# A change to a kernel

A Trainium2 kernel in raw Bass. Each change is traced through the code before it is run; then its result is given, and at the end why.

## The inputs

From the reference program:

~~~python
kernel_name = 'mk_adj_preln_d1_adj_r2_66b612'
~~~

The reference program's inputs, by name, type and shape:

~~~text
x: float32 [8, 1024, 128]
adj: float32 [8, 1024, 1024]
nodemask: int32 [8, 1024]
L0_gnn_Wr1: float32 [128, 128]
L0_gnn_Wx1: float32 [128, 128]
L0_gnn_b1: float32 [128]
L0_gnn_g1: float32 [128]
L0_gnn_be1: float32 [128]
L0_gnn_Wr2: float32 [128, 128]
L0_gnn_Wx2: float32 [128, 128]
L0_gnn_b2: float32 [128]
L0_gnn_g2: float32 [128]
L0_gnn_be2: float32 [128]
L0_gnn_Wr3: float32 [128, 128]
L0_gnn_Wx3: float32 [128, 128]
L0_gnn_b3: float32 [128]
L0_gnn_g3: float32 [128]
L0_gnn_be3: float32 [128]
L0_gnn_Wl: float32 [384, 128]
L0_gnn_bl: float32 [128]
~~~

## The kernel

This version passes the check below. Parts that the changes do not touch are left out, as marked.

~~~python
from contextlib import ExitStack
import concourse.bass as bass
from concourse import mybir
F32, BF16, F16 = mybir.dt.float32, mybir.dt.bfloat16, mybir.dt.float16
F8, I32 = mybir.dt.float8e4, mybir.dt.int32
ALU, ACT, AX = mybir.AluOpType, mybir.ActivationFunctionType, mybir.AxisListType
P = 128
NB, N, D = 8, 1024, 128
NT = N // P
LAYERS = 3
BANK = 512
EDGE = 2048.0
SHIFT = 1024.0
NEVER = 4096.0
FAR = 9000.0
ALL = 1000.0
ROUND = 1.5 * 2.0 ** 23
SWEEPS = [3, 6, 6, 5, 4, 4, 5, 6]
STEPS = 9
GAP, FEW, HALF, SOME, CODE, PARITY, SMALL, HIT, EVEN = range(1, STEPS + 1)
SLOTS = 4
RING = 3
WZ = 3 * P + 1
ZROW = WZ + 1
BN_EPS, LN_EPS, NORM_EPS = 1e-5, 1e-5, 1e-12
def pieces(lo, hi):
    cuts = [lo] + [c for c in range(BANK, N, BANK) if lo < c < hi] + [hi]
    return list(zip(cuts[:-1], cuts[1:]))
def order():
    tasks = [("C", 0, b) for b in range(NB)]
    for i in range(NT):
        jobs = []
        if i:
# ... lines 34 to 57 left out
TASKS = order()
USES = [u for kind, i, b in TASKS if kind in "CPVDXH"
        for u in ((("L", i, b), ("M", i, b)) if kind == "D" and i else
                  (("L", i, b),) if kind == "D" else ((kind, i, b),))]
SLOT = {use: n % RING for n, use in enumerate(USES)}
BEFORE = {use: USES[n - RING] if n >= RING else None for n, use in enumerate(USES)}
def count(use):
    kind, i, b = use
    return (i - (kind == "M")) * NB + b + 1
def sweep_number(i, k):
    return sum(SWEEPS[:i]) + i + k
def build(nc, x, adj, nodemask, wr, wx, bias, gain, shift, wl, bl, out):
    with ExitStack() as ctx:
        def sb(name, shape, dt):
            return ctx.enter_context(nc.sbuf_tensor(name, shape, dt))
        def pb(name, shape, dt=F32):
            return ctx.enter_context(nc.psum_tensor(name, shape, dt))
        def sem(name):
            return ctx.enter_context(nc.semaphore(name))
        graph = sb("graph", [P, NT, NB, N], F8)
        codes = sb("codes", [P, 2 * NB * N], F16)
        ranks = codes[:, :].rearrange("p (q b m) -> p q b m", q=2, b=NB)
        ysum = codes[:, :].bitcast(F32).rearrange("p (b t d) -> p b t d", b=NB, t=NT)
        rT = sb("rT", [P, NB, N], F32)
        arena = sb("arena", [P, (SLOTS + 9) * N], F32)
        taken = [0]
        def cut(words, dt=F32):
            taken[0] += words
            piece = arena[:, taken[0] - words:taken[0]]
            return piece if dt == F32 else piece.bitcast(dt)
        stage = cut(SLOTS * N).rearrange("p (s j c) -> p s j c", s=SLOTS, j=NT)
        hit_rows = cut(4 * N, BF16).rearrange("p (k q m) -> p k q m", k=4, q=2)
        low_codes = cut(N, F16).rearrange("p (q m) -> p q m", q=2)
        diag_codes = cut(N, F16).rearrange("p (q m b) -> p q m b", q=2, b=NB)
        hit = cut(N // 2, BF16).rearrange("p (m b) -> p m b", b=NB)
        last_edge = cut(N // 2, BF16).rearrange("p (m b) -> p m b", b=NB)
        diag_low = cut(N, BF16).rearrange("p (q b c) -> p q b c", q=2, b=NB)
        diag_up = cut(N, BF16).rearrange("p (q b c) -> p q b c", q=2, b=NB)
        taken[0] = 0
        zo = cut(4 * N).rearrange("p (q t c) -> p q t c", q=2, t=NT)
        parts = cut(NT * ZROW, BF16).rearrange("p (q t c) -> p q t c", q=2, t=NT)
        rest = cut(N).rearrange("p (t d) -> p t d", t=NT)
        sage = cut(2 * N).rearrange("p (q t d) -> p q t d", q=2, t=NT)
        squares = cut(N // 2, BF16)
        part_sum = cut(4 * D).rearrange("p (q t d) -> p q t d", q=2, t=2)
        shift_wide = cut(2 * P).rearrange("p (q c) -> p q c", q=2)
        rowconst = cut(2 * D)
        wcur = cut(3 * D)
        wscaled = cut(3 * D)
        xin = sb("xin", [P, 2, NT, D], F32)
        kept_diag = sb("kept_diag", [P, 2, P], BF16)
        stair = sb("stair", [P, N], BF16)
        eye = sb("eye", [P, P], BF16)
        neg_eye = sb("neg_eye", [P, P], BF16)
        off_eye = sb("off_eye", [P, P], F16)
        low_mask = sb("low_mask", [P, P], F32)
        up_mask = sb("up_mask", [P, P], F32)
        eye32 = sb("eye32", [P, P], F32)
        pool_dot = sb("pool_dot", [1, 1], F32)
        ones = sb("ones", [P, 1], BF16)
        zeros = sb("zeros", [P, NB], BF16)
        mask_rows = sb("mask_rows", [NB * NT, P], I32)
        vectors = sb("vectors", [NB * NT + 2 * LAYERS, P], F32)
        columns = sb("columns", [P, NB * NT + 2 * LAYERS], F32)
        mask = columns[:, 0:NB * NT].rearrange("p (b t) -> p b t", b=NB)
        live = sb("live", [P, NB, NT], F32)
        left_right = sb("left_right", [P, 2, NB], F32)
        gap0, few_at, some_at, last_at = (sb(n, [P, NB], F32) for n in
                                          ("gap0", "few_at", "some_at", "last_at"))
        last_code = sb("last_code", [P, NB], F16)
        gap = sb("gap", [P, 2, NB], F32)
# ... lines 129 to 135 left out
        wraw = sb("wraw", [P, LAYERS, 3 * D], F32)
        bias_wide = sb("bias_wide", [P, LAYERS, 2 * D], F32)
        head_const = sb("head_const", [P, D], F32)
        degree = sb("degree", [P, 2, 2], F32)
        norms = sb("norms", [P, 4, NT], F32)
        moments = sb("moments", [P, 2, NB], F32)
        bn = sb("bn", [P, 10], F32)
        affine = sb("affine", [P, 2], F32)
        ring = pb("ring", [P, RING, 2 * BANK])
        counts = pb("counts", [P, BANK])
        spare = pb("spare", [P, BANK])
        removed = counts[:, 0:NB]
        agg_ps = ring[:, 0:2, :].rearrange("p s (k c) -> p s k c", k=2)
        turn_ps = ring[:, 2, :]
        prod_ps = [counts, spare]
        adj_in = [sem(f"adj_in{s}") for s in range(SLOTS)]
        x_in = [sem(f"x_in{s}") for s in range(2)]
        params_in, mask_in = sem("params_in"), sem("mask_in")
        consts_made, rows_ready = sem("consts_made"), sem("rows_ready")
        pool_step, cast_done, diag_codes_ready = sem("pool_step"), sem("cast_done"), sem("diag_codes_ready")
        columns_ps, columns_ready = sem("columns_ps"), sem("columns_ready")
        ps_ready = {k: sem(f"ps_ready_{k}") for k in "CPVLMXH"}
        ps_free = {k: sem(f"ps_free_{k}") for k in "CPVLMXH"}
        removed_ready = sem("removed_ready")
        setup_step, sweep_step = sem("setup_step"), sem("sweep_step")
        final_step, changed_ready, flag_ps, flag_ready = (
            sem(n) for n in ("final_step", "changed_ready", "flag_ps", "flag_ready"))
        more_step = [sem(f"more_step{i}") for i in range(NT)]
        more_removed = [sem(f"more_removed{i}") for i in range(NT)]
        hits_up, hits_low, kept_step = sem("hits_up"), sem("hits_low"), sem("kept_step")
        ln_sum, ln_centred, ln_squared, ln_var, ln_root, ln_scale, ln_done = (
            sem(n) for n in ("ln_sum", "ln_centred", "ln_squared", "ln_var", "ln_root", "ln_scale",
                             "ln_done"))
        prep_step, wide_ready, rowconst_ps = sem("prep_step"), sem("wide_ready"), sem("rowconst_ps")
# ... lines 170 to 183 left out
        def slot(use):
            return ring[:, SLOT[use], :]
        def hits(kind, i, b):
            k = 0 if kind == "U" else 2
            return hit_rows[:, k, b % 2, :], hit_rows[:, k + 1, b % 2, :]
        block = ctx.enter_context(nc.Block())
        @block.sync
        def _(sp):
            sp.dma_start(mask_rows[:, :], nodemask.rearrange("b (t p) -> (b t) p", p=P)).then_inc(mask_in, 16)
            for l in range(LAYERS):
                r = NB * NT + l
                sp.dma_start(vectors[r:r + 1, :], gain[l].unsqueeze(0)).then_inc(params_in, 16)
                sp.dma_start(vectors[r + LAYERS:r + LAYERS + 1, :], shift[l].unsqueeze(0)).then_inc(params_in, 16)
            for n in range(NT * NB):
                i, b = divmod(n, NB)
                if n >= SLOTS:
                    sp.wait_ge(cast_done, n - SLOTS + 1)
                tiles = adj[b, i * P:N, i * P:(i + 1) * P].rearrange("(j p) c -> p j c", p=P)
                sp.dma_start(stage[:, n % SLOTS, 0:NT - i, :], tiles).then_inc(adj_in[n % SLOTS], 16)
                if n in (NB, NB + 1):
                    g = n - NB
                    sp.dma_start(xin[:, g, :, :], x[g].rearrange("(t p) d -> p t d", p=P)).then_inc(x_in[g], 16)
            for l in range(LAYERS):
                for k, w in enumerate((wr, wx, wl)):
                    src = w[l] if k < 2 else wl[l * D:(l + 1) * D, :]
                    sp.dma_start(wraw[:, l, k * D:(k + 1) * D], src).then_inc(params_in, 16)
                sp.dma_start(bias_wide[:, l, D:2 * D], bias[l].unsqueeze(0).broadcast_to([P, D])
                             ).then_inc(params_in, 16)
            sp.dma_start(head_const[:, :], bl.unsqueeze(0).broadcast_to([P, D])).then_inc(params_in, 16)
            for b in range(NB):
                if b < 2:
                    sp.wait_ge(ps_ready["H"], NB)
                else:
                    sp.wait_ge(out_ready, b - 1)
                    sp.wait_ge(stored, 16 * (b - 1))
                sp.dma_start(xin[:, b % 2, :, :], x[b].rearrange("(t p) d -> p t d", p=P)
                             ).then_inc(xout_in[b % 2], 16)
                if b >= 1:
                    sp.wait_ge(out_ready, b)
                    sp.dma_start(out[b - 1].rearrange("(t p) d -> p t d", p=P),
                                 xin[:, (b - 1) % 2, :, :]).then_inc(stored, 16)
            sp.wait_ge(out_ready, NB)
            sp.dma_start(out[NB - 1].rearrange("(t p) d -> p t d", p=P),
                         xin[:, (NB - 1) % 2, :, :]).then_inc(stored, 16)
            sp.wait_ge(stored, 16 * NB)
        @block.gpsimd
        def _(pool):
            made = 0
            for tile, value in ((eye[:, :], 0.0), (neg_eye[:, :], 0.0), (eye32[:, :], 0.0),
# ... lines 233 to 235 left out
                made += 1
                pool.memset(tile, value).then_inc(pool_step, 1)
            pool.wait_ge(pool_step, made)
            def select(tile, op, fill, sign):
                return pool.affine_select(out=tile, in_=tile, compare_op=op, fill=fill, base=0,
                                          pattern=[[sign, P]], channel_multiplier=-sign)
            select(eye[:, :], ALU.not_equal, 1.0, 1).then_inc(consts_made, 1)
            select(neg_eye[:, :], ALU.not_equal, -1.0, 1).then_inc(consts_made, 1)
            select(eye32[:, :], ALU.not_equal, 1.0, 1).then_inc(consts_made, 1)
            select(off_eye[:, :], ALU.not_equal, 0.0, 1).then_inc(consts_made, 1)
            select(low_mask[:, :], ALU.is_ge, 0.0, -1).then_inc(consts_made, 1)
            select(up_mask[:, :], ALU.is_gt, 0.0, 1).then_inc(consts_made, 1)
            select(stair[:, 0:P], ALU.is_ge, 0.0, 1).then_inc(pool_step, 1)
            pool.wait_ge(pool_step, made + 1)
            select(stair[:, 0:P], ALU.not_equal, EDGE, 1).then_inc(consts_made, 1)
            pool.wait_ge(consts_made, 7)
            step = made + 1
            def cast(i, b, step):
                n = i * NB + b
                pool.wait_ge(adj_in[n % SLOTS], 16 * (n // SLOTS + 1))
                diag = stage[:, n % SLOTS, 0, :]
                if i >= 2:
                    pool.wait_ge(ps_ready["P"], (i - 2) * NB + b + 1)
                pool.tensor_tensor(diag_low[:, i % 2, b, :], diag, low_mask[:, :], ALU.mult).then_inc(pool_step, 1)
                pool.tensor_tensor(diag_up[:, i % 2, b, :], diag, up_mask[:, :], ALU.mult).then_inc(pool_step, 1)
                pool.wait_ge(pool_step, step + 2)
                if i + 1 < NT:
                    pool.tensor_copy(graph[:, i + 1:NT, b, i * P:(i + 1) * P],
                                     stage[:, n % SLOTS, 1:NT - i, :], saturate=False).then_inc(cast_done, 1)
                else:
                    pool.memset(pool_dot[:, :], 0.0).then_inc(cast_done, 1)
                return step + 2
            def norm_input(b):
                pool.wait_ge(ln_sum, b + 1)
                xc = xin[:, b % 2, :, :]
                xsq = rT[:, b, :].rearrange("p (t d) -> p t d", t=NT)
                pool.tensor_tensor(xc, xc,
                                   lnm[:, b % 2, :].unsqueeze(2).broadcast_to([P, NT, D]),
                                   ALU.subtract).then_inc(ln_centred, 1)
                pool.wait_ge(ln_centred, b + 1)
                pool.tensor_tensor(xsq, xc, xc, ALU.mult).then_inc(ln_squared, 1)
                pool.wait_ge(ln_scale, b + 1)
                pool.wait_ge(ln_squared, b + 1)
                pool.tensor_tensor(xc, xc,
                                   lnv[:, 2, :].unsqueeze(2).broadcast_to([P, NT, D]),
                                   ALU.mult).then_inc(ln_done, 1)
            for b in range(NB):
                step = cast(0, b, step)
            for b in range(NB):
                step = cast(1, b, step)
            for kind, i, b in TASKS:
                if kind == "C" and b == NB - 1:
                    pool.wait_ge(ps_free["C"], (i + 1) * NB)
                    d = ranks[:, i % 2, :, 0:P]
                    pool.tensor_tensor(d, d, off_eye[:, :].unsqueeze(1).broadcast_to([P, NB, P]),
                                       ALU.mult).then_inc(pool_step, 1)
                    step += 1
                    pool.wait_ge(pool_step, step)
                    if i >= 2:
                        pool.wait_ge(final_step, (i - 1) * 7)
                    pool.tensor_copy(diag_codes[:, i % 2, :, :].rearrange("p m b -> p b m"), d
                                     ).then_inc(diag_codes_ready, 1)
                elif kind == "P" and i + 2 < NT:
                    step = cast(i + 2, b, step)
                elif kind == "H":
                    norm_input(b)
            def split(l, b):
                n = l * NB + b
                pool.wait_ge(top_ready, n + 1)
                pool.tensor_tensor(rest[:, :, :], zo[:, b % 2, :, 0:D], parts[:, b % 2, :, 0:D],
                                   ALU.subtract).then_inc(rest_ready, 1)
                pool.wait_ge(mid_ready, n + 1)
                pool.tensor_tensor(parts[:, b % 2, :, 2 * D:3 * D], rest[:, :, :],
                                   parts[:, b % 2, :, D:2 * D], ALU.subtract).then_inc(low_ready, 1)
                pool.wait_ge(low_ready, n + 1)
            pool.wait_ge(start_step, 1)
            pool.memset(parts[:, :, :, 3 * D:WZ], 1.0).then_inc(pool_step, 1)
            pool.wait_ge(pool_step, step + 1)
            with pool.Fori(0, LAYERS) as l:
                for b in range(NB):
                    split(l, b)
        @block.vector
        def _(dve):
            dve.wait_ge(mask_in, 16)
            dve.tensor_copy(vectors[0:NB * NT, :], mask_rows[:, :]).then_inc(rows_ready, 1)
            dve.wait_ge(columns_ps, 1)
            dve.tensor_copy(columns[:, :], spare[:, 0:NB * NT + 2 * LAYERS]).then_inc(columns_ready, 1)
            dve.wait_ge(columns_ready, 1)
            dve.tensor_scalar(live[:, :, :], mask, 0.0, None, ALU.not_equal).then_inc(columns_ready, 1)
            dve.wait_ge(columns_ready, 2)
            def setup(i):
# ... lines 327 to 333 left out
                dve.tensor_tensor(gap0[:, :], u, l0, ALU.subtract).then_inc(setup_step, 1)
                dve.scalar_tensor_tensor(few_at[:, :], u, FAR - 5.0, alive, ALU.add, ALU.mult).then_inc(setup_step, 1)
                dve.scalar_tensor_tensor(some_at[:, :], u, FAR - 0.5, alive, ALU.add, ALU.mult).then_inc(setup_step, 1)
                dve.tensor_scalar(last_at[:, :], u, -1.0, FAR - SHIFT + 1.0, ALU.mult, ALU.add).then_inc(setup_step, 1)
                dve.tensor_scalar(last_code[:, :], u, SHIFT - 1.0, None, ALU.add).then_inc(setup_step, 1)
                dve.wait_ge(setup_step, n + 6)
                dve.tensor_scalar(gap0[:, :], gap0[:, :], 0.5, 0.25, ALU.mult, ALU.add).then_inc(setup_step, 1)
                dve.tensor_scalar(few_at[:, :], few_at[:, :], -FAR, None, ALU.add).then_inc(setup_step, 1)
                dve.tensor_scalar(some_at[:, :], some_at[:, :], -FAR, None, ALU.add).then_inc(setup_step, 1)
                dve.wait_ge(diag_codes_ready, i + 1)
                dve.tensor_tensor(last_edge[:, :, :], diag_codes[:, i % 2, :, :],
                                  last_code[:, :].unsqueeze(1).broadcast_to([P, P, NB]),
                                  ALU.is_equal).then_inc(setup_step, 1)
                dve.wait_ge(setup_step, n + 10)
            def sweep(i, gap_now, done, at, with_hits):
                dve.scalar_tensor_tensor(gap_now, removed, 0.5, gap0[:, :], ALU.mult, ALU.add).then_inc(done, 1)
                dve.wait_ge(done, at + GAP)
                dve.tensor_tensor(few[:, :], gap_now, few_at[:, :], ALU.is_ge).then_inc(done, 1)
# ... lines 352 to 358 left out
                dve.wait_ge(done, at + SOME)
                dve.tensor_tensor(small[:, :], few[:, :], some[:, :], ALU.mult).then_inc(done, 1)
                dve.wait_ge(done, at + CODE)
                if with_hits:
# ... lines 363 to 370 left out
            def final(i):
# ... lines 372 to 389 left out
                up_code, up_from, low_code, low_from = (hit_at[:, k, i % 2, :] for k in range(4))
                dve.tensor_tensor(edge_a[:, :], even[:, :], last_at[:, :], ALU.mult).then_inc(final_step, 1)
                dve.tensor_tensor(left[:, :], left_right[:, 0, :], removed, ALU.subtract).then_inc(final_step, 1)
                dve.tensor_copy(up_code, code[:, :]).then_inc(final_step, 1)
# ... lines 394 to 397 left out
                dve.wait_ge(final_step, n + 5)
                dve.tensor_scalar(up_from, edge_b[:, :], -1.0, FAR, ALU.mult, ALU.add).then_inc(final_step, 1)
                dve.wait_ge(final_step, n + 6)
                dve.tensor_tensor(low_from, up_from, left[:, :], ALU.add).then_inc(final_step, 1)
                dve.wait_ge(final_step, n + 7)
            def mark(kind, i, b):
# ... lines 404 to 410 left out
                else:
                    src, done, k = low_codes[:, b % 2, 0:width], hits_low, 2
                    dve.wait_ge(ps_free["V"], n + 1)
                    if b >= 2:
                        dve.wait_ge(ps_ready["L" if not i else "M"], n - 1 - (NB if i else 0))
                    elif i:
                        before = n - 2
                        pi = before // NB
                        dve.wait_ge(ps_ready["L" if not pi else "M"], before + 1 - (NB if pi else 0))
                one, two = hits(kind, i, b)
                dve.tensor_scalar(one[:, 0:width], src, hit_at[:, k, i % 2, b:b + 1], None,
# ... lines 422 to 424 left out
            for kind, i, b in TASKS:
# ... lines 426 to 439 left out
                elif kind == "X":
                    dve.wait_ge(ps_ready["X"], i * NB + b + 1)
                    dve.tensor_scalar(graph[:, i, b, i * P:(i + 1) * P], slot(("X", i, b))[:, 0:P], 0.0,
                                      None, ALU.is_gt, saturate=False).then_inc(ps_free["X"], 1)
                elif kind == "H":
                    dve.wait_ge(x_in[b % 2], 16 * (b // 2 + 1))
                    if b >= 2:
                        dve.wait_ge(ln_centred, b - 1)
                    if b:
                        dve.wait_ge(ln_var, 3 * b)
                    dve.tensor_reduce(lnv[:, 0, :], xin[:, b % 2, :, :], AX.X, ALU.add).then_inc(ln_var, 1)
                    dve.wait_ge(ln_var, 3 * b + 1)
                    dve.tensor_scalar(lnm[:, b % 2, :], lnv[:, 0, :], 1.0 / D, None, ALU.mult).then_inc(ln_sum, 1)
                    dve.wait_ge(ln_squared, b + 1)
                    dve.tensor_reduce(lnv[:, 0, :], rT[:, b, :].rearrange("p (t d) -> p t d", t=NT), AX.X, ALU.add).then_inc(ln_var, 1)
                    dve.wait_ge(ln_var, 3 * b + 2)
                    if b:
                        dve.wait_ge(ln_scale, b)
                    dve.tensor_scalar(lnv[:, 1, :], lnv[:, 0, :], 1.0 / D, LN_EPS, ALU.mult, ALU.add).then_inc(ln_var, 1)
                    dve.wait_ge(ln_root, b + 1)
                    if b:
                        dve.wait_ge(ln_done, b)
                    dve.reciprocal(lnv[:, 2, :], lnv[:, 1, :]).then_inc(ln_scale, 1)
            for k in "CPVLXH":
                dve.wait_ge(ps_free[k], NB if k == "H" else NT * NB)
            dve.wait_ge(ps_free["M"], (NT - 1) * NB)
            dve.wait_ge(params_in, 16 * (6 + 4 * LAYERS + 1))
            dve.memset(affine[:, 0:1], 1.0).then_inc(prep_step, 1)
            dve.memset(affine[:, 1:2], 0.0).then_inc(prep_step, 1)
            dve.memset(ysum[:, :, :, :].rearrange("p b t d -> p (b t d)"), 0.0).then_inc(start_step, 1)
            dve.wait_ge(start_step, 1)
            dve.wait_ge(prep_step, 2)
            def products(l, b):
                for k in range(NT // 2):
                    n = (l * NB + b) * 4 + k
                    dve.wait_ge(prod_ready, n + 1)
                    dve.tensor_tensor(zo[:, b % 2, 2 * k:2 * k + 2, :],
                                      prod_ps[k % 2][:, :].rearrange("p (t c) -> p t c", t=2),
                                      rowconst[:, :].unsqueeze(1).broadcast_to([P, 2, 2 * D]),
                                      ALU.add).then_inc(prod_free, 1)
            def combine(l, b):
                for k in range(4):
# ... lines 482 to 490 left out
                    for h in range(2):
                        t = 2 * k + h
                        dve.scalar_tensor_tensor(sage[:, b % 2, t, :], part_sum[:, k % 2, h, :],
                                                 degree[:, 1, h:h + 1], zo[:, b % 2, t, D:2 * D],
                                                 ALU.mult, ALU.add).then_inc(sage_ready, 1)
                    dve.wait_ge(sage_ready, 2 * (n + 1))
            def unit(l, b):
# ... lines 498 to 502 left out
                dve.wait_ge(norm_step, 3 * n + 2)
                dve.tensor_tensor(norms[:, 3, :], norms[:, 3, :], mask[:, b, :], ALU.mult).then_inc(norm_step, 1)
                dve.wait_ge(norm_step, 3 * n + 3)
                dve.tensor_tensor(sage[:, b % 2, :, :], sage[:, b % 2, :, :],
                                  norms[:, 3, :].unsqueeze(2).broadcast_to([P, NT, D]),
                                  ALU.mult).then_inc(unit_ready, 1)
                dve.wait_ge(unit_ready, n + 1)
            PREP, BN = 2, 8
            with dve.Fori(0, LAYERS) as l:
                at = 2 + l * PREP
                lw = wraw[:, bass.ds(l, 1), :].rearrange("p a c -> p (a c)")
                dve.tensor_copy(wcur[:, :], lw).then_inc(prep_step, 1)
                dve.tensor_copy(shift_wide[:, 0, :], affine[:, 1:2].broadcast_to([P, P])).then_inc(wide_ready, 1)
                dve.wait_ge(prep_step, at + 1)
                dve.tensor_scalar(wscaled[:, 0:2 * D], wcur[:, 0:2 * D], affine[:, 0:1], None, ALU.mult
# ... lines 518 to 532 left out
                dve.wait_ge(bn_step, c + 1)
                dve.tensor_scalar(bn[:, 2:4], bn[:, 0:2], 1.0 / (NB * N), None, ALU.mult).then_inc(bn_step, 1)
                dve.wait_ge(bn_step, c + 2)
                dve.tensor_tensor(bn[:, 4:5], bn[:, 2:3], bn[:, 2:3], ALU.mult).then_inc(bn_step, 1)
                dve.wait_ge(bn_step, c + 3)
                dve.tensor_tensor(bn[:, 5:6], bn[:, 3:4], bn[:, 4:5], ALU.subtract).then_inc(bn_step, 1)
# ... lines 539 to 544 left out
                bcol = columns[:, bass.ds(l + NB * NT + LAYERS, 1)]
                dve.tensor_tensor(affine[:, 0:1], gcol, bn[:, 8:9], ALU.mult).then_inc(bn_step, 1)
                dve.wait_ge(bn_step, c + 6)
                dve.tensor_tensor(bn[:, 4:5], bn[:, 2:3], affine[:, 0:1], ALU.mult).then_inc(bn_step, 1)
                dve.wait_ge(bn_step, c + 7)
                dve.tensor_tensor(affine[:, 1:2], bcol, bn[:, 4:5], ALU.subtract).then_inc(bn_step, 1)
                dve.wait_ge(bn_step, c + 8)
                dve.tensor_copy(shift_wide[:, 1, :], affine[:, 1:2].broadcast_to([P, P])).then_inc(bn_wide, 1)
                dve.tensor_scalar(wscaled[:, 2 * D:3 * D], wcur[:, 2 * D:3 * D], affine[:, 0:1], None,
                                  ALU.mult).then_inc(head_w, 1)
                dve.wait_ge(head_ps, l + 1)
                dve.tensor_tensor(head_const[:, :], head_const[:, :], prod_ps[0][:, 0:D], ALU.add
# ... lines 557 to 565 left out
            for b in range(NB):
# ... lines 567 to 573 left out
                dve.wait_ge(xout_in[b % 2], 16 * (b // 2 + 1))
                dve.tensor_tensor(xin[:, b % 2, :, :], xin[:, b % 2, :, :], y, ALU.add).then_inc(out_ready, 1)
        @block.scalar
        def _(act):
            for kind, i, b in TASKS:
                if kind == "C":
                    use = ("C", i, b)
                    act.wait_ge(ps_ready["C"], count(use))
                    if i >= 2:
                        act.wait_ge(hits_up, 2 * ((i - 2) * NB + b + 1))
                    act.activation(ranks[:, i % 2, b, 0:N - i * P], slot(use)[:, 0:N - i * P], ACT.Copy,
                                   bias=-SHIFT).then_inc(ps_free["C"], 1)
                elif kind == "P":
                    use = ("P", i, b)
                    act.wait_ge(ps_ready["P"], count(use))
                    act.activation(graph[:, i, b, i * P:N], slot(use)[:, 0:N - i * P], ACT.Copy,
                                   saturate=False).then_inc(ps_free["P"], 1)
                elif kind == "V":
                    use = ("V", i, b)
                    act.wait_ge(ps_ready["V"], count(use))
                    n = count(use)
                    if n > 2:
# ... lines 596 to 598 left out
                elif kind == "D":
                    use = ("L", i, b)
                    act.wait_ge(ps_ready["L"], count(use))
                    n = count(use)
                    if n > 2:
                        act.wait_ge(ps_ready["X"], n - 2)
                    act.activation(kept_diag[:, b % 2, :], slot(use)[:, i * P:(i + 1) * P], ACT.Copy
                                   ).then_inc(ps_free["L"] if not i else kept_step, 1)
                    if i:
                        act.activation(graph[:, i, b, 0:i * P], slot(use)[:, 0:i * P], ACT.Copy,
                                       saturate=False).then_inc(ps_free["L"], 1)
                        use = ("M", i, b)
                        act.wait_ge(ps_ready["M"], count(use))
                        act.activation(graph[:, 0:i, b, i * P:(i + 1) * P],
                                       slot(use)[:, 0:i * P].rearrange("p (j c) -> p j c", j=i), ACT.Copy,
                                       saturate=False).then_inc(ps_free["M"], 1)
                elif kind == "H":
                    act.wait_ge(ln_var, 3 * b + 3)
                    act.activation(lnv[:, 1, :], lnv[:, 1, :], ACT.Sqrt).then_inc(ln_root, 1)
                    act.wait_ge(ps_ready["H"], b + 1)
                    act.activation(rT[:, b, :], slot(("H", 0, b)), ACT.Relu).then_inc(ps_free["H"], 1)
                    if b + 2 < NB:
                        act.dma_start(xin[:, b % 2, :, :], x[b + 2].rearrange("(t p) d -> p t d", p=P)
                                      ).then_inc(x_in[b % 2], 16)
            def top(l, b):
                act.wait_ge(prod_free, (l * NB + b + 1) * 4)
                act.activation(parts[:, b % 2, :, 0:D], zo[:, b % 2, :, 0:D], ACT.Copy).then_inc(top_ready, 1)
            def middle(l, b):
                act.wait_ge(rest_ready, l * NB + b + 1)
                act.activation(parts[:, b % 2, :, D:2 * D], rest[:, :, :], ACT.Copy).then_inc(mid_ready, 1)
            def lengths(l, b):
                n = l * NB + b
                for t in range(NT):
                    if t % 2 == 0:
                        act.wait_ge(sage_ready, n * NT + t + 2)
                    act.activation(squares[:, t * D:(t + 1) * D], sage[:, b % 2, t, :], ACT.Square,
                                   accum_out=norms[:, 0, t:t + 1]).then_inc(squared, 1)
                act.wait_ge(squared, (n + 1) * NT)
                act.activation(norms[:, 1, :], norms[:, 0, :], ACT.Sqrt).then_inc(root_ready, 1)
            def turn_out(l, b):
                n = l * NB + b
                act.wait_ge(turn_ready, n + 1)
                act.activation(rT[:, b, :], turn_ps, ACT.Relu, accum_out=moments[:, 0, b:b + 1]
                               ).then_inc(moments_ready, 1)
                act.wait_ge(moments_ready, 2 * n + 1)
                act.activation(squares, rT[:, b, :], ACT.Square, accum_out=moments[:, 1, b:b + 1]
                               ).then_inc(moments_ready, 1)
                act.wait_ge(moments_ready, 2 * n + 2)
            act.wait_ge(pool_step, 10 + 1 + 2 * NT * NB + NT + 1)
            with act.Fori(0, LAYERS) as l:
                top(l, 0)
                middle(l, 0)
                top(l, 1)
                middle(l, 1)
                for b in range(NB):
                    lengths(l, b)
                    if b + 2 < NB:
                        top(l, b + 2)
                    if b:
                        turn_out(l, b - 1)
                    if b + 2 < NB:
# ... lines 660 to 664 left out
        def _(pe):
            def mm(out_, lhsT, rhs, start, stop):
                return pe.matmul(out_, lhsT, rhs, start=start, stop=stop)
            pe.wait_ge(consts_made, 7)
            pe.wait_ge(rows_ready, 1)
            pe.wait_ge(params_in, 16 * 2 * LAYERS)
            nv = NB * NT + 2 * LAYERS
            mm(spare[:, 0:nv], vectors[:, :], eye32[0:nv, 0:nv], True, True).then_inc(columns_ps, 1)
            def ready_slot(use):
                old = BEFORE[use]
                if old:
                    pe.wait_ge(ps_free[old[0]], count(old))
            def original(i, j, b):
                return diag_low[:, i % 2, b, :] if i == j else graph[:, j, b, i * P:(i + 1) * P]
            def prefix(ps, tiles, width):
                for first, (at, tile) in enumerate(tiles):
                    for lo, hi in pieces(at, width):
                        last = mm(ps[:, lo:hi], tile, stair[:, lo - at:hi - at], first == 0,
                                  at + P >= min(width, (lo // BANK + 1) * BANK))
                return last
            def minus(ps, marks, width, stop):
                for n, row in enumerate(marks):
                    for lo, hi in pieces(0, width):
                        last = mm(ps[:, lo:hi], neg_eye[:, :], row[:, lo:hi], False, stop and n == 1)
                return last
            def upper_ranks(i, b):
                use = ("C", i, b)
                ready_slot(use)
                pe.wait_ge(cast_done, i * NB + b + 1)
                prefix(slot(use), [((j - i) * P, original(i, j, b)) for j in range(i, NT)],
                       N - i * P).then_inc(ps_ready["C"], 1)
            def block_counts(i):
                pe.wait_ge(cast_done, (i + 1) * NB)
                if i:
                    pe.wait_ge(ps_free["P"], i * NB)
                    pe.wait_ge(final_step, i * 7)
                mm(removed, eye[:, :], zeros[:, :], True, False)
                for b in range(NB):
                    col = counts[:, NB + b:NB + b + 1]
                    for j in range(i):
                        mm(col, graph[:, j, b, i * P:(i + 1) * P], ones[:, :], False, False)
                    mm(col, diag_up[:, i % 2, b, :], ones[:, :], False, False)
                    col = counts[:, 2 * NB + b:2 * NB + b + 1]
                    for j in range(i, NT):
                        last = mm(col, original(i, j, b), ones[:, :], False, j == NT - 1 and b == NB - 1)
                last.then_inc(removed_ready, 1)
            def count_removed(i, done, at):
                pe.wait_ge(done, at)
                for b in range(NB):
                    mm(removed[:, b:b + 1], diag_up[:, i % 2, b, :], small[:, b:b + 1], b == 0, False)
                for b in range(NB):
                    mm(removed[:, b:b + 1], last_edge[:, :, b], even[:, b:b + 1], False, False)
                for b in range(NB):
                    last = mm(removed[:, b:b + 1], hit[:, :, b], ones[:, :], False, b == NB - 1)
                return last
            def test(i):
                g = sweep_number(i, SWEEPS[i])
                pe.wait_ge(sweep_step, STEPS * g + HIT)
                if i:
                    pe.wait_ge(flag_ready, i)
                pe.matmul(spare[0:1, 0:NB], ones[:, :], changed[:, :], start=True, stop=True).then_inc(flag_ps, 1)
                pe.wait_ge(flag_ready, i + 1)
                more = pe.value_load(flag[0:1, 0:1], min_val=0, max_val=P)
                with pe.If(more > 0):
                    with pe.Fori(0, P) as k:
                        count_removed(i, more_step[i], (k + 1) * STEPS).then_inc(more_removed[i], 1)
            def rows_after(i, b):
                use = ("P", i, b)
                ready_slot(use)
                ps, width = slot(use), N - i * P
                for j in range(i, NT):
                    at = (j - i) * P
                    mm(ps[:, at:at + P], original(i, j, b), eye[:, :], at % BANK == 0, False)
                pe.wait_ge(hits_up, 2 * (i * NB + b + 1))
                minus(ps, hits("U", i, b), width, True).then_inc(ps_ready["P"], 1)
            def lower_ranks(i, b):
                use = ("V", i, b)
                ready_slot(use)
                pe.wait_ge(ps_free["P"], i * NB + b + 1)
                prefix(slot(use), [(j * P, graph[:, j, b, i * P:(i + 1) * P]) for j in range(i + 1)],
                       (i + 1) * P).then_inc(ps_ready["V"], 1)
            def kept(i, b):
                use = ("L", i, b)
# ... lines 748 to 750 left out
                for j in range(i + 1):
                    mm(ps[:, j * P:(j + 1) * P], graph[:, j, b, i * P:(i + 1) * P], eye[:, :],
                       j * P % BANK == 0, False)
                minus(ps, hits("L", i, b), width, True).then_inc(ps_ready["L"], 1)
                if i:
                    use = ("M", i, b)
                    ready_slot(use)
                    ps = slot(use)
                    for j in range(i):
                        part = ps[:, j * P:(j + 1) * P]
                        mm(part, eye[:, :], graph[:, j, b, i * P:(i + 1) * P], j * P % BANK == 0, False)
                        for n, row in enumerate(hits("L", i, b)):
                            last = mm(part, row[:, j * P:(j + 1) * P], neg_eye[:, :], False,
                                      n == 1 and (j == i - 1 or (j + 1) * P % BANK == 0))
                    last.then_inc(ps_ready["M"], 1)
            def diagonal(i, b):
                use = ("X", i, b)
                ready_slot(use)
                if i:
                    pe.wait_ge(kept_step, (i - 1) * NB + b + 1)
                else:
                    pe.wait_ge(ps_free["L"], b + 1)
                tile = kept_diag[:, b % 2, :]
                mm(slot(use)[:, 0:P], tile, eye[:, :], True, False)
                mm(slot(use)[:, 0:P], eye[:, :], tile, False, True).then_inc(ps_ready["X"], 1)
            for kind, i, b in TASKS:
                if kind == "C":
# ... lines 778 to 793 left out
                elif kind == "H":
# ... lines 795 to 797 left out
                    for t in range(NT):
                        last = pe.transpose(slot(use)[:, t * P:(t + 1) * P], xin[:, b % 2, t, :], eye32[:, :])
                    last.then_inc(ps_ready["H"], 1)
            for k in "CPVLXH":
                pe.wait_ge(ps_free[k], NB if k == "H" else NT * NB)
            pe.wait_ge(ps_free["M"], (NT - 1) * NB)
            def products(l, b):
                for t in range(NT):
                    n = (l * NB + b) * 4 + t // 2
                    k = (t // 2) % 2
                    if t % 2 == 0 and (b or t >= 4):
                        pe.wait_ge(prod_free, n - 1)
                    last = mm(prod_ps[k][:, (t % 2) * 2 * D:(t % 2 + 1) * 2 * D],
                              rT[:, b, t * P:(t + 1) * P], wscaled[:, 0:2 * D], True, True)
                    if t % 2:
                        last.then_inc(prod_ready, 1)
# ... lines 814 to 826 left out
            def turn(l, b):
                n = l * NB + b
                pe.wait_ge(unit_ready, n + 1)
                if b:
                    pe.wait_ge(moments_ready, 2 * n)
                for t in range(NT):
                    last = pe.transpose(turn_ps[:, t * P:(t + 1) * P], sage[:, b % 2, t, :], eye32[:, :])
                last.then_inc(turn_ready, 1)
# ... lines 835 to 865 left out
_INS = ["x", "adj", "nodemask"]
_OUT = (NB, N, D)
def kernel(**inputs):
# ... lines 869 to 873 left out
    for name, value in inputs.items():
        a = np.ascontiguousarray(value)
        arrays[f"in_{name}"] = a
        aps[name] = nc.dram_tensor(f"in_{name}", a.shape, mybir.dt.from_np(a.dtype), kind="ExternalInput").ap()
    result = nc.dram_tensor("result", _OUT, F32, kind="ExternalOutput").ap()
    def each(stem):
        return [aps[f"L0_gnn_{stem}{l}"] for l in (1, 2, 3)]
# ... lines 881 to 884 left out
~~~

## The check

Each version is built for the chip and then run in the instruction-level simulator with its race detector on. The run must end, and the outputs must be finite and agree with the reference within bounds. A version can fail by a data race, a semaphore race, a deadlock, NaN or inf, wrong values, a read of memory that it has not written, or a refusal by the build. The simulator fills memory that was never written with NaN and refuses most reads of bytes that still belong to an earlier tile.

## Change 1, to the kernel above

~~~diff
--- before.py
+++ after.py
@@ -18,7 +18,7 @@
 SWEEPS = [3, 6, 6, 5, 4, 4, 5, 6]
 STEPS = 9
 GAP, FEW, HALF, SOME, CODE, PARITY, SMALL, HIT, EVEN = range(1, STEPS + 1)
-SLOTS = 4
+AHEAD = 3
 RING = 3
 WZ = 3 * P + 1
 ZROW = WZ + 1
@@ -79,13 +79,12 @@
         ranks = codes[:, :].rearrange("p (q b m) -> p q b m", q=2, b=NB)
         ysum = codes[:, :].bitcast(F32).rearrange("p (b t d) -> p b t d", b=NB, t=NT)
         rT = sb("rT", [P, NB, N], F32)
-        arena = sb("arena", [P, (SLOTS + 9) * N], F32)
+        arena = sb("arena", [P, 13 * N], F32)
         taken = [0]
         def cut(words, dt=F32):
             taken[0] += words
             piece = arena[:, taken[0] - words:taken[0]]
             return piece if dt == F32 else piece.bitcast(dt)
-        stage = cut(SLOTS * N).rearrange("p (s j c) -> p s j c", s=SLOTS, j=NT)
         hit_rows = cut(4 * N, BF16).rearrange("p (k q m) -> p k q m", k=4, q=2)
         low_codes = cut(N, F16).rearrange("p (q m) -> p q m", q=2)
         diag_codes = cut(N, F16).rearrange("p (q m b) -> p q m b", q=2, b=NB)
@@ -113,7 +112,6 @@
         low_mask = sb("low_mask", [P, P], F32)
         up_mask = sb("up_mask", [P, P], F32)
         eye32 = sb("eye32", [P, P], F32)
-        pool_dot = sb("pool_dot", [1, 1], F32)
         ones = sb("ones", [P, 1], BF16)
         zeros = sb("zeros", [P, NB], BF16)
         mask_rows = sb("mask_rows", [NB * NT, P], I32)
@@ -148,11 +146,11 @@
         agg_ps = ring[:, 0:2, :].rearrange("p s (k c) -> p s k c", k=2)
         turn_ps = ring[:, 2, :]
         prod_ps = [counts, spare]
-        adj_in = [sem(f"adj_in{s}") for s in range(SLOTS)]
+        adj_in = [sem(f"adj_in{i}") for i in range(NT)]
         x_in = [sem(f"x_in{s}") for s in range(2)]
-        params_in, mask_in = sem("params_in"), sem("mask_in")
+        params_in, mask_in, weights_in = sem("params_in"), sem("mask_in"), sem("weights_in")
         consts_made, rows_ready = sem("consts_made"), sem("rows_ready")
-        pool_step, cast_done, diag_codes_ready = sem("pool_step"), sem("cast_done"), sem("diag_codes_ready")
+        pool_step, triangles_ready, diag_codes_ready = sem("pool_step"), sem("triangles_ready"), sem("diag_codes_ready")
         columns_ps, columns_ready = sem("columns_ps"), sem("columns_ready")
         ps_ready = {k: sem(f"ps_ready_{k}") for k in "CPVLMXH"}
         ps_free = {k: sem(f"ps_free_{k}") for k in "CPVLMXH"}
@@ -194,22 +192,15 @@
                 r = NB * NT + l
                 sp.dma_start(vectors[r:r + 1, :], gain[l].unsqueeze(0)).then_inc(params_in, 16)
                 sp.dma_start(vectors[r + LAYERS:r + LAYERS + 1, :], shift[l].unsqueeze(0)).then_inc(params_in, 16)
-            for n in range(NT * NB):
-                i, b = divmod(n, NB)
-                if n >= SLOTS:
-                    sp.wait_ge(cast_done, n - SLOTS + 1)
-                tiles = adj[b, i * P:N, i * P:(i + 1) * P].rearrange("(j p) c -> p j c", p=P)
-                sp.dma_start(stage[:, n % SLOTS, 0:NT - i, :], tiles).then_inc(adj_in[n % SLOTS], 16)
-                if n in (NB, NB + 1):
-                    g = n - NB
-                    sp.dma_start(xin[:, g, :, :], x[g].rearrange("(t p) d -> p t d", p=P)).then_inc(x_in[g], 16)
+            for g in range(2):
+                sp.dma_start(xin[:, g, :, :], x[g].rearrange("(t p) d -> p t d", p=P)).then_inc(x_in[g], 16)
             for l in range(LAYERS):
                 for k, w in enumerate((wr, wx, wl)):
                     src = w[l] if k < 2 else wl[l * D:(l + 1) * D, :]
-                    sp.dma_start(wraw[:, l, k * D:(k + 1) * D], src).then_inc(params_in, 16)
+                    sp.dma_start(wraw[:, l, k * D:(k + 1) * D], src).then_inc(weights_in, 16)
                 sp.dma_start(bias_wide[:, l, D:2 * D], bias[l].unsqueeze(0).broadcast_to([P, D])
-                             ).then_inc(params_in, 16)
-            sp.dma_start(head_const[:, :], bl.unsqueeze(0).broadcast_to([P, D])).then_inc(params_in, 16)
+                             ).then_inc(weights_in, 16)
+            sp.dma_start(head_const[:, :], bl.unsqueeze(0).broadcast_to([P, D])).then_inc(weights_in, 16)
             for b in range(NB):
                 if b < 2:
                     sp.wait_ge(ps_ready["H"], NB)
@@ -250,21 +241,18 @@
             select(stair[:, 0:P], ALU.not_equal, EDGE, 1).then_inc(consts_made, 1)
             pool.wait_ge(consts_made, 7)
             step = made + 1
-            def cast(i, b, step):
-                n = i * NB + b
-                pool.wait_ge(adj_in[n % SLOTS], 16 * (n // SLOTS + 1))
-                diag = stage[:, n % SLOTS, 0, :]
+            def load(i, b):
+                tiles = adj[b, i * P:N, i * P:(i + 1) * P].rearrange("(j p) c -> p j c", p=P)
+                pool.dma_start(graph[:, i:NT, b, i * P:(i + 1) * P], tiles).then_inc(adj_in[i], 16)
+            def triangles(i):
+                pool.wait_ge(adj_in[i], 16 * NB)
                 if i >= 2:
-                    pool.wait_ge(ps_ready["P"], (i - 2) * NB + b + 1)
-                pool.tensor_tensor(diag_low[:, i % 2, b, :], diag, low_mask[:, :], ALU.mult).then_inc(pool_step, 1)
-                pool.tensor_tensor(diag_up[:, i % 2, b, :], diag, up_mask[:, :], ALU.mult).then_inc(pool_step, 1)
-                pool.wait_ge(pool_step, step + 2)
-                if i + 1 < NT:
-                    pool.tensor_copy(graph[:, i + 1:NT, b, i * P:(i + 1) * P],
-                                     stage[:, n % SLOTS, 1:NT - i, :], saturate=False).then_inc(cast_done, 1)
-                else:
-                    pool.memset(pool_dot[:, :], 0.0).then_inc(cast_done, 1)
-                return step + 2
+                    pool.wait_ge(ps_ready["P"], (i - 1) * NB)
+                diag = graph[:, i, :, i * P:(i + 1) * P]
+                for tile, mask_ in ((diag_low, low_mask), (diag_up, up_mask)):
+                    pool.tensor_tensor(tile[:, i % 2, :, :], diag,
+                                       mask_[:, :].unsqueeze(1).broadcast_to([P, NB, P]),
+                                       ALU.mult).then_inc(triangles_ready, 1)
             def norm_input(b):
                 pool.wait_ge(ln_sum, b + 1)
                 xc = xin[:, b % 2, :, :]
@@ -279,10 +267,11 @@
                 pool.tensor_tensor(xc, xc,
                                    lnv[:, 2, :].unsqueeze(2).broadcast_to([P, NT, D]),
                                    ALU.mult).then_inc(ln_done, 1)
-            for b in range(NB):
-                step = cast(0, b, step)
-            for b in range(NB):
-                step = cast(1, b, step)
+            for i in range(AHEAD):
+                for b in range(NB):
+                    load(i, b)
+            triangles(0)
+            triangles(1)
             for kind, i, b in TASKS:
                 if kind == "C" and b == NB - 1:
                     pool.wait_ge(ps_free["C"], (i + 1) * NB)
@@ -295,8 +284,11 @@
                         pool.wait_ge(final_step, (i - 1) * 7)
                     pool.tensor_copy(diag_codes[:, i % 2, :, :].rearrange("p m b -> p b m"), d
                                      ).then_inc(diag_codes_ready, 1)
-                elif kind == "P" and i + 2 < NT:
-                    step = cast(i + 2, b, step)
+                elif kind == "P":
+                    if i + AHEAD < NT:
+                        load(i + AHEAD, b)
+                    if b == NB - 1 and i + 2 < NT:
+                        triangles(i + 2)
                 elif kind == "H":
                     norm_input(b)
             def split(l, b):
@@ -463,7 +455,7 @@
             for k in "CPVLXH":
                 dve.wait_ge(ps_free[k], NB if k == "H" else NT * NB)
             dve.wait_ge(ps_free["M"], (NT - 1) * NB)
-            dve.wait_ge(params_in, 16 * (6 + 4 * LAYERS + 1))
+            dve.wait_ge(weights_in, 16 * (4 * LAYERS + 1))
             dve.memset(affine[:, 0:1], 1.0).then_inc(prep_step, 1)
             dve.memset(affine[:, 1:2], 0.0).then_inc(prep_step, 1)
             dve.memset(ysum[:, :, :, :].rearrange("p b t d -> p (b t d)"), 0.0).then_inc(start_step, 1)
@@ -644,7 +636,7 @@
                 act.activation(squares, rT[:, b, :], ACT.Square, accum_out=moments[:, 1, b:b + 1]
                                ).then_inc(moments_ready, 1)
                 act.wait_ge(moments_ready, 2 * n + 2)
-            act.wait_ge(pool_step, 10 + 1 + 2 * NT * NB + NT + 1)
+            act.wait_ge(pool_step, 10 + 1 + NT + 1)
             with act.Fori(0, LAYERS) as l:
                 top(l, 0)
                 middle(l, 0)
@@ -690,11 +682,11 @@
             def upper_ranks(i, b):
                 use = ("C", i, b)
                 ready_slot(use)
-                pe.wait_ge(cast_done, i * NB + b + 1)
+                pe.wait_ge(triangles_ready, 2 * (i + 1))
                 prefix(slot(use), [((j - i) * P, original(i, j, b)) for j in range(i, NT)],
                        N - i * P).then_inc(ps_ready["C"], 1)
             def block_counts(i):
-                pe.wait_ge(cast_done, (i + 1) * NB)
+                pe.wait_ge(triangles_ready, 2 * (i + 1))
                 if i:
                     pe.wait_ge(ps_free["P"], i * NB)
                     pe.wait_ge(final_step, i * 7)
~~~

### Trace

1. The diff in order.
- Constants: `SLOTS` goes, `AHEAD = 3` comes.
- `arena` becomes `13 * N` words; the `stage` cut goes, so every first-phase cut moves down by 4N words.
- `pool_dot` goes.
- Semaphores: `adj_in` is now one per block column (8), `weights_in` is new, `triangles_ready` replaces `cast_done`.
- SP: staged adjacency loads go; the two `xin` loads come early; weight loads count on `weights_in`.
- Pool: `cast` becomes `load` (a DMA into `graph`) plus `triangles` (two wide multiplies); the prologue and the "P" branch change.
- DVE waits on `weights_in`; ACT's `pool_step` total shrinks; PE waits on `triangles_ready` in `upper_ranks` and `block_counts`.

2. Arena. First-phase cuts in words: hit_rows 0–4096, low_codes 4096–5120, diag_codes 5120–6144, hit 6144–6656, last_edge 6656–7168, diag_low 7168–8192, diag_up 8192–9216. Second phase: 4096 + 8·386 = 3088 + 1024 + 2048 + 512 + 512 + 256 + 256 + 384 + 384 = 12560, against 13312. The old arena was (4+9)N, the same size, so SBUF does not grow.

3. Do the moved cuts create a new overlap in time? `zo` now lies on `hit_rows`, and `parts` on the code and edge tiles. DVE writes `zo` only after it waits for every `ps_free` total and `prod_ready`. Pool's `memset(parts[..., 3 * D:WZ])` waits `start_step` 1, which DVE raises after the same `ps_free` waits. ACT's `top` waits `prod_free`, later still. The PE readers of `hit_rows` and `diag_low` finish before their `ps_ready`, hence before `ps_free`. `wcur` and `wscaled`, at 11792–12560, now meet no first-phase tile. The overlap is ordered.

4. Is the new DMA legal? `adj` went by SP's DMA into float32 `stage`, so it is float32; `graph` is fp8. This is a cast during DMA, which the Trainium skill's DMA page allows only from GpSimd, and `pool.dma_start` is GpSimd. For i=0, source and destination are both [128, 8, 128], dim 0 carries partitions and the last dim is contiguous; for i=7 they are [128, 1, 128]. The largest transfer has 1024 runs, about 64 per engine plus completion, far from a 65,535-style bound. The skill gives the Pool carveout only as 16 KiB per partition; at 16 bytes a descriptor, one transfer stays small, and 24 queued ones rely on the ring draining, which needs no later instruction.

5. Who else touches the destination of `load(i, b)`? It writes rows j ≥ i of block column i. ACT's P(k) writes row k, columns ≥ k. ACT's L(k) writes row k, columns < k; ACT's M(k) writes rows < k of column k; DVE's X(k) writes the diagonal of k. For load(3), issued at P(0, b), the concurrent engine writes have k at most 1 or 2 and lie in rows 0–2: disjoint from rows 3–7. For the new diagonal byte range `graph[:, i, b, iP:(i+1)P]`, the first later writer is ACT's P(i). Its `ps_ready["P"]` comes after PE's C(i), which waited `triangles_ready` 2(i+1), so both diagonal reads are finished. Closed by that wait.

6. Data into PE. `triangles(i)` waits `adj_in[i]` ≥ 128, the full total of eight DMAs, so no intermediate value is trusted. Its two multiplies then raise `triangles_ready`: 2 for i=0, 4 for i=1, 16 for i=7. PE's `original(i, j, b)` with j > i reads the DMA bytes directly; the order runs DMA, Pool wait, multiply completion, PE wait. Both multiplies must finish to reach 2(i+1), since the earlier ones account for only 2i and two more are needed.

7. Reuse of `diag_low` and `diag_up`. `triangles(2)` overwrites half 0 after `ps_ready["P"]` ≥ (2−1)·8 = 8, all of P(0). i=7 waits 48, all of P(5). `rows_after` is the last printed reader of `diag_low`, and PE matmuls complete in program order, so the earlier counts on `diag_up` are covered too.

8. Operands of `triangles`: `diag` is [128, 8, 128] fp8 from `graph[:, i, :, ...]`, the mask is broadcast to [128, 8, 128] float32, the output is bf16. All are in SBUF and start at partition 0. Each Q7 core stays on its own partitions. Off-diagonal blocks already passed through fp8, so the diagonal values now take the same conversion; binary adjacency is exact in it.

9. Deadlock? Pool at P(i, 7) waits `adj_in[i+2]`, whose loads went out at P(i−1, b) or in the prologue (0, 1, 2), and then all P(i). The old code released C(i+2, b) after P(i, b); the new one releases all of C(i+2) after P(i, 7). Would PE meet C(i+2, 0) before P(i, 7)? `order` is left out. The printed `block_counts(i+1)` needs `ps_free["P"]` ≥ (i+1)·8, so every P(i) must be issued before the sweeps of i+1, and `final_step` ≥ (i−1)·7 before `diag_codes` fits C(i) being made during sweep i−1. That favours all P(i) ahead of C(i+2) without proving it. The residual risk stays open.

10. `pool_step`. Up to the main loop it is 10 memsets + 1 select; eight `off_eye` multiplies add NT; the `parts` memset adds 1. ACT waits 10+1+NT+1 = 20, which matches. `step` is no longer raised by `triangles`, and those multiplies no longer raise `pool_step`, so Pool's waits on `step` agree.

11. Parameter semaphores. SP now issues the weights without a gate. PE waits `params_in` ≥ 96, the six vector rows; had the weights shared that semaphore, they could have met this wait early. They use `weights_in`: 4·3+1 = 13 DMAs, 208, equal to DVE's `16 * (4 * LAYERS + 1)`. `wraw`, `bias_wide` and `head_const` are separate tensors outside the arena, so early arrival overwrites nothing printed.

12. `xin` g=0,1 loads early into its own tensor; H's wait on `x_in[b % 2]` ≥ 16 is unchanged, and ACT issues the later refills. The output loop still waits `ps_ready["H"]`. No printed earlier use of `xin` exists.

13. Weighing. The riskiest new access is the DMA into `graph`'s diagonal together with direct PE reads; `pe.wait_ge(triangles_ready, 2 * (i + 1))` after the full `adj_in[i]` wait closes it. The only open danger is a hang if the unseen task order interleaves C(i+2) with P(i), which the printed waits make unlikely. The forecast is a pass.

Verdict before the run: it passes the check (chance of passing: 77 in 100).

### Result

The version passed the check.

## Why change 1 passed

A near version failed with a semaphore race:

~~~text
SemaphoreRace: PE (I-4939) waits for semaphore $110 params_in >= 96, which can be met by SP (I-53) (incremented it to 16), SP (I-54) (incremented it to 32), SP (I-55) (incremented it to 48), SP (I-56) (incremented it to 64), SP (I-57) (incremented it to 80), SP (I-58) (incremented it to 96) and also by SP (I-56) (incremented it to 64), SP (I-57) (incremented it to 80), SP (I-58) (incremented it to 96), SP (I-61) (incremented it to 112), SP (I-62) (incremented it to 128), SP (I-63) (incremented it to 144): on hardware the wait may pass after either.
~~~

From that version to this one:

~~~diff
--- before.py
+++ after.py
@@ -149,5 +149,5 @@
         adj_in = [sem(f"adj_in{i}") for i in range(NT)]
         x_in = [sem(f"x_in{s}") for s in range(2)]
-        params_in, mask_in = sem("params_in"), sem("mask_in")
+        params_in, mask_in, weights_in = sem("params_in"), sem("mask_in"), sem("weights_in")
         consts_made, rows_ready = sem("consts_made"), sem("rows_ready")
         pool_step, triangles_ready, diag_codes_ready = sem("pool_step"), sem("triangles_ready"), sem("diag_codes_ready")
@@ -198,8 +198,8 @@
                 for k, w in enumerate((wr, wx, wl)):
                     src = w[l] if k < 2 else wl[l * D:(l + 1) * D, :]
-                    sp.dma_start(wraw[:, l, k * D:(k + 1) * D], src).then_inc(params_in, 16)
+                    sp.dma_start(wraw[:, l, k * D:(k + 1) * D], src).then_inc(weights_in, 16)
                 sp.dma_start(bias_wide[:, l, D:2 * D], bias[l].unsqueeze(0).broadcast_to([P, D])
-                             ).then_inc(params_in, 16)
-            sp.dma_start(head_const[:, :], bl.unsqueeze(0).broadcast_to([P, D])).then_inc(params_in, 16)
+                             ).then_inc(weights_in, 16)
+            sp.dma_start(head_const[:, :], bl.unsqueeze(0).broadcast_to([P, D])).then_inc(weights_in, 16)
             for b in range(NB):
                 if b < 2:
@@ -456,5 +456,5 @@
                 dve.wait_ge(ps_free[k], NB if k == "H" else NT * NB)
             dve.wait_ge(ps_free["M"], (NT - 1) * NB)
-            dve.wait_ge(params_in, 16 * (6 + 4 * LAYERS + 1))
+            dve.wait_ge(weights_in, 16 * (4 * LAYERS + 1))
             dve.memset(affine[:, 0:1], 1.0).then_inc(prep_step, 1)
             dve.memset(affine[:, 1:2], 0.0).then_inc(prep_step, 1)
~~~

The change could most easily have broken on a semaphore: removing the staged loads also removes what kept SP's weight loads late. PE waits `pe.wait_ge(params_in, 16 * 2 * LAYERS)`, which is 96, for the six gain and shift rows.

In the kernel before the change, the weights raised that same `params_in`. SP, however, first went through `sp.wait_ge(cast_done, n - SLOTS + 1)`, up to 60. Casts with i >= 2 wait `ps_ready["P"]`, which PE raises only after its wait for 96. The weight increments therefore came after that wait.

After the change only two `xin` loads stand between the row loads and the weights. The near version still counted both on `params_in`. Its message gives the intended six, I-53 to I-58, and an alternative six, I-56 to I-58 with I-61 to I-63: three increments of 16 from later loads stand in for I-53 to I-55. By their place in SP's program those three are likely weight loads.

The deciding rule behind the message: a DMA increment that a wait does not count must be ordered after the wait or after the increments that it counts. The Trainium skill's DMA page agrees that completion is not FIFO per issuing engine. `weights_in` keeps the rule, with 13 loads and a DVE wait of 208.

The graph data has its own closing lines: Pool waits `adj_in[i]` for 128, and PE waits `triangles_ready`.

The trace in hindsight. The forecast was right. Step 11 decided it: it named the early wait at 96 that the near version's message shows, and counted 13 loads and 208 correctly. Step 6 closes the data path from DMA to PE.



Step 9 rested on the left-out `order`; the pass settles in the simulator that no hang follows. Step 4's trust in the ring draining was a guess, and a simulator pass says nothing about the chip's ring. Step 8's binary adjacency is not printed; the pass shows only that the outputs stay within bounds. Step 6 does not test whether the multiplies of `triangles(1)` could fill the wait for 2; the checker raised no race there.

To carry over. When a change removes gated loads from a DMA queue, check whether those gates also kept later loads from counting on a semaphore whose partial total another engine awaits. If so, and if that wait is to stay at the partial total, the later loads need their own semaphore, or an order after that wait or after the increments that it counts.
